# A change to a kernel

A Trainium2 kernel in raw Bass. Each change is traced through the code before it is run; then its result is given, and at the end why.

## The inputs

From the reference program:

~~~python
kernel_name = 'mk_gnn_resnorm_d1_gnn_r8_9b1783'
~~~

The reference program's inputs, by name, type and shape:

~~~text
x: float32 [6250, 256]
src: int32 [106250]
dst: int32 [106250]
edge_weight1: float32 [106250, 1]
L0_gnn_Wq: float32 [256, 256]
L0_gnn_Wk: float32 [256, 256]
L0_gnn_Wv: float32 [256, 256]
L0_gnn_Wp: float32 [256, 256]
L0_gnn_bp: float32 [256]
L0_gnn_ln1_g: float32 [256]
L0_gnn_ln1_b: float32 [256]
L0_gnn_ln2_g: float32 [256]
L0_gnn_ln2_b: float32 [256]
L0_gnn_W1: float32 [256, 1024]
L0_gnn_b1: float32 [1024]
L0_gnn_W2: float32 [1024, 256]
L0_gnn_b2: float32 [256]
~~~

## The kernel

This version passes the check below. Parts that the changes do not touch are left out, as marked.

~~~python
import numpy as np
import concourse.bass as bass
from concourse import mybir
from concourse.alu_op_type import AluOpType as ALU
from contextlib import ExitStack
f32, i32, bf16 = mybir.dt.float32, mybir.dt.int32, mybir.dt.bfloat16
ACT = mybir.ActivationFunctionType
AX = mybir.AxisListType
P = 128
N, DIM, H, HD = 6250, 256, 8, 32
E = 106250
FFN = 4 * DIM
EPS = 1e-5
NT = 125
T_TILES = N // NT
E_TILES = -(-E // P)
STEPS = E_TILES + T_TILES - 1
BLK = 8
BLOCKS = STEPS // BLK
RING = 3
CT = 7
TAB = CT * P
HC = HD + 1
XC = H * HC
KVC = DIM + XC
ROW_FIRST, ROW_LAST = NT, NT + 1
NO_ROW = 127
BIG = 1e30
NQ = P + 1
SENT = 1000000
CH = 5
CHUNKS = T_TILES // CH
XW = CH * NT + 3
XT_COLS = 2 * N + XW - CH * NT
def tables_and_projections(nc, dram, sbuf):
    q_parts, t_acc = sbuf["q_parts"], sbuf["t_acc"]
    with ExitStack() as ctx:
        def sb(name, shape, dt):
            return ctx.enter_context(nc.sbuf_tensor("a_" + name, shape, dt))
        def pb(name, shape, dt):
            return ctx.enter_context(nc.psum_tensor("a_" + name, shape, dt))
        def sem(name):
            return ctx.enter_context(nc.semaphore(name))
# ... lines 44 to 76 left out
        before = sb("before", [P, CT], f32)
        after = sb("after", [P, CT], f32)
# ... lines 79 to 150 left out
        def _(sp):
# ... lines 152 to 158 left out
            def load_chunk(n, chunk):
                sp.dma_start(xc[:, n], xt[:, :, bass.ds(chunk * (CH * NT), XW)]).then_inc(x_in[n], 16)
            load_chunk(0, 0)
            load_chunk(1, 1)
            def store(tile, r, n):
                sp.wait_ge(kv_out, 2 * tile + 6)
                sp.sem_inc(sp_go, 1)
                sp.dma_start(dram["kv"][bass.ds(tile * NT, NT), :], kvst[0:NT, r, :]).then_inc(kv_stored[r], 16)
            with sp.Fori(0, CHUNKS // 2) as k:
                for n in range(2):
# ... lines 169 to 215 left out
        def _(act):
# ... lines 217 to 220 left out
            with act.Fori(0, CHUNKS // 2) as k:
                for m in range(10):
                    r = m % 5
                    act.wait_ge(kv_made, 10 * k + m + 1)
                    act.wait_ge(kv_stored[r], 32 * k + 16 + 16 * (m // 5))
                    nc.scalar.activation(kvst[0:NT, r, 0:DIM], kv_ps[m % 2][0:NT, 0:DIM], ACT.Copy).then_inc(kv_out, 1)
                    nc.scalar.activation(
                        kvst[0:NT, r, DIM:KVC].rearrange("p (h c) -> p h c", c=HC)[:, :, 0:HD],
                        kv_ps[m % 2][0:NT, DIM:2 * DIM].rearrange("p (h c) -> p h c", c=HD), ACT.Copy).then_inc(kv_out, 1)
            for c in range(CT):
                for n, dst in enumerate((idx_t, bias_t)):
                    act.wait_ge(tab_turned, 2 * c + n + 1)
                    nc.scalar.activation(dst[:, c, :], tab_ps[n][:, 0:P], ACT.Copy).then_inc(tab_copied, 1)
            act.wait_ge(tab_copied, 2 * CT)
            act.dma_start(dram["idx"].rearrange("p (c s) -> p c s", c=CT), idx_t[:]).then_inc(tabs_out, 16)
            act.dma_start(dram["bias_t"].rearrange("p (c s) -> p c s", c=CT), bias_t[:]).then_inc(tabs_out, 16)
            with act.Fori(0, CHUNKS // 2) as k:
                def high(p):
                    act.wait_ge(q_made, 5 * k + p + 1)
                    nc.scalar.activation(q_parts[:, bass.ds(10 * k + 2 * p, 2), 0:DIM], q_two[p], ACT.Copy).then_inc(q_hi, 1)
                def middle(p):
                    act.wait_ge(q_rest_ready, 5 * k + p + 1 + 5)
                    nc.scalar.activation(q_parts[:, bass.ds(10 * k + 2 * p, 2), DIM:2 * DIM], q_rest[p],
                                         ACT.Copy).then_inc(q_mid, 1)
                high(0)
                for p in range(1, 5):
# ... lines 247 to 251 left out
        def _(dve):
            done = [0]
            def step(ins):
                done[0] += 1
                ins.then_inc(made, 1)
                dve.wait_ge(made, done[0])
            V = nc.vector
            def split(n):
                step(V.tensor_tensor(wrk[0][:], row[:], row[:], ALU.mult))
                step(V.tensor_copy(hot[:, n, 0], wrk[0][:]))
                step(V.tensor_tensor(hot[:, n, 1], wrk[0][:], hot[:, n, 0], ALU.subtract))
                step(V.tensor_copy(hot[:, n, 2], row[:]))
# ... lines 264 to 319 left out
                def rest(p):
                    dve.wait_ge(q_hi, 5 * k + p + 1)
                    dve.wait_ge(q_lo, 5 * k + p + 1)
                    V.tensor_tensor(q_rest[p], q_two[p], q_parts[:, bass.ds(10 * k + 2 * p, 2), 0:DIM],
                                    ALU.subtract).then_inc(q_rest_ready, 1)
                def low(p):
                    dve.wait_ge(q_mid, 5 * k + p + 1)
                    tiles = bass.ds(10 * k + 2 * p, 2)
                    V.tensor_tensor(q_parts[:, tiles, 2 * DIM:3 * DIM], q_rest[p], q_parts[:, tiles, DIM:2 * DIM],
                                    ALU.subtract).then_inc(q_lo, 1)
                rest(0)
                for p in range(1, 5):
                    rest(p)
                    low(p - 1)
                low(4)
def edge_loop(nc, dram, sbuf):
    q_parts, t_acc = sbuf["q_parts"], sbuf["t_acc"]
    with ExitStack() as ctx:
        def sb(name, shape, dt):
            return ctx.enter_context(nc.sbuf_tensor("b_" + name, shape, dt))
        def pb(name, shape, dt):
            return ctx.enter_context(nc.psum_tensor("b_" + name, shape, dt))
        def sem(name):
            return ctx.enter_context(nc.semaphore(name))
        PE, DVE = mybir.EngineType.PE, mybir.EngineType.DVE
        kv = sb("kv", [P, RING * BLK, KVC], f32)
        pick_t = sb("pick_t", [P, RING, BLK * P], bf16)
        sum_w = sb("sum_w", [P, BLK * P], f32)
        xw = sb("xw", [P, 4, XC], f32)
        prod = sb("prod", [P, 2, 2, DIM], f32)
        lanes = sb("lanes", [P, BLK, XC], f32)
        flat = lanes[:].rearrange("p s c -> p (s c)")
        L = BLK * H
        nq = [flat[0:L, n * 132:n * 132 + NQ] for n in range(RING)]
        fwd = flat[0:L, 400:400 + P]
        seg_max = flat[0:L, 528:528 + P]
        K0, KN = 64, 5
        factors = flat.bitcast(bf16)
        rowf = [factors[K0:K0 + KN, n * BLK * P:(n + 1) * BLK * P] for n in range(RING)]
        modf = factors[K0:K0 + KN, RING * BLK * P:(RING + 1) * BLK * P]
        grid_f = sb("grid_f", [P, P], f32)
        grid = sb("grid", [P, P], bf16)
        idx = sb("idx", [P, RING, BLK], i32)
        bias = sb("bias", [P, RING, BLK], f32)
        tiles = sb("tiles", [1, RING, BLK], i32)
        score = sb("score", [P, RING, L], f32)
        diff = sb("diff", [P, L], f32)
        prob = sb("prob", [P, L], f32)
        one = sb("one", [P, 1], f32)
        ident = sb("ident", [P, P], f32)
        q_ps = [pb(f"q_ps{n}", [P, 2, DIM], f32) for n in range(2)]
        o_ps = [pb(f"o_ps{n}", [P, 512], f32) for n in range(4)]
        hot_ps = pb("hot_ps", [P, 512], f32)
        turn_ps = pb("turn_ps", [P, 512], f32)
        score_t = turn_ps[0:L, 0:P]
        max_e = turn_ps[:, P:P + L]
        consts = sem("consts2")
        rows_set = sem("rows_set")
        grid_in = sem("grid_in")
        grid_ready = sem("grid_ready")
        idx_in = [sem(f"idx_in{n}") for n in range(RING)]
        row_in = [sem(f"row_in{n}") for n in range(RING)]
        bias_in = [sem(f"bias_in{n}") for n in range(RING)]
        tiles_in = [sem(f"tiles_in{n}") for n in range(RING)]
        nq_in = [sem(f"nq_in{n}") for n in range(RING)]
        mod_in = sem("mod_in")
        gathered = [sem(f"gathered{n}") for n in range(RING)]
        kv_free = sem("kv_free")
        pool_go = sem("pool_go")
        pe_go = sem("pe_go")
        dve_go = sem("dve_go")
        sp_go = sem("sp_go")
        hot_made = sem("hot_made")
        hot_used = sem("hot_used")
        q_ready = sem("q_ready")
        prod_done = sem("prod_done")
        reduced = sem("reduced")
        score_ready = sem("score_ready")
        score_turned = sem("score_turned")
        fwd_done = sem("fwd_done")
        max_ready = sem("max_ready")
        max_turned = sem("max_turned")
        diff_ready = sem("diff_ready")
        prob_ready = sem("prob_ready")
        x_ready = sem("x_ready")
        summed = sem("summed")
        acc_done = sem("acc_done")
        cut_copied = sem("cut_copied")
        cut_stored = [sem(f"cut_stored{n}") for n in range(2)]
        max_stored = sem("max_stored")
        block = ctx.enter_context(nc.Block())
        TURNS = BLOCKS // RING
        @block.gpsimd
        def _(pool):
            nc.gpsimd.memset(one[:], 1.0).then_inc(consts, 1)
            nc.gpsimd.memset(ident[:], 0.0).then_inc(consts, 1)
            pool.wait_ge(consts, 2)
            nc.gpsimd.affine_select(out=ident[:], in_=ident[:], compare_op=ALU.not_equal, fill=1.0, base=0,
                                    pattern=[[-1, P]], channel_multiplier=1).then_inc(consts, 1)
            def gather(b, turn, q):
                pool.wait_ge(idx_in[q], 16 * turn + 16)
                pool.sem_inc(pool_go, 1)
                pool.wait_ge(kv_free, b + 1)
                pool.sem_inc(pool_go, 1)
                for j in range(BLK):
                    nc.gpsimd.indirect_dma_start(
                        out=kv[:, q * BLK + j, :], out_offset=None, in_=dram["kv"],
                        in_offset=bass.IndirectOffsetOnAxis(ap=idx[:, q, j:j + 1], axis=0)).then_inc(gathered[q], 16)
            with pool.Fori(0, TURNS) as k:
                for q in range(RING):
                    gather(RING * k + q, k, q)
            for b in range(RING * TURNS, BLOCKS):
                gather(b, TURNS, b % RING)
        @block.sync
        def _(sp):
            def load_idx(b, turn, q):
                sp.wait_ge(gathered[q], BLK * 16 * turn)
                sp.sem_inc(sp_go, 1)
                sp.dma_start(idx[:, q, :], dram["idx"][:, bass.ds(b * BLK, BLK)]).then_inc(idx_in[q], 16)
            def load_tiles(b, q):
                sp.dma_start(tiles[:, q, :], dram["tile"][:, bass.ds(b * BLK, BLK)]).then_inc(tiles_in[q], 16)
            def load_bias(b, q):
                sp.dma_start(bias[:, q, :], dram["bias_t"][:, bass.ds(b * BLK, BLK)]).then_inc(bias_in[q], 16)
            def load_nq(b, q):
                sp.dma_start(nq[q], dram["nq"][bass.ds(b * BLK, BLK), :].unsqueeze(1)
                             .to_broadcast([BLK, H, NQ])).then_inc(nq_in[q], 16)
            def store_max(b):
                sp.wait_ge(max_ready, b + 1)
                sp.sem_inc(sp_go, 1)
                for n, at in enumerate((0, P - 1)):
                    sp.dma_start(dram["cut_max"][n:n + 1, bass.ds(b * L, L)].rearrange("o l -> l o"),
                                 seg_max[:, at:at + 1], allow_slow_non_contiguous=True).then_inc(max_stored, 16)
            def store_cut(b, half):
                sp.wait_ge(cut_copied, BLK * b + 4 * half + 4 + 4)
                sp.sem_inc(sp_go, 1)
                sp.dma_start(dram["cut"][:, bass.ds(b * BLK + 4 * half, 4), :],
                             lanes[ROW_FIRST:ROW_LAST + 1, 4 * half:4 * half + 4, :]).then_inc(cut_stored[half], 16)
            def load_rows(b, q):
                sp.dma_start(rowf[q][0:3, :].rearrange("g (s e) -> g s e", e=P),
                             dram["hot"][0, :, bass.ds(b * BLK, BLK), :]).then_inc(row_in[q], 16)
            def load_mod(b):
                sp.dma_start(modf[0:3, :].rearrange("g (s e) -> g s e", e=P),
                             dram["hot"][1, :, bass.ds(b * BLK, BLK), :]).then_inc(mod_in, 16)
            def slot(b, turn, q):
                if not isinstance(b, int) or b + 3 < BLOCKS:
                    load_idx(b + 3, turn + 1, q)
                if not isinstance(b, int) or b + 3 < BLOCKS:
                    sp.wait_ge(hot_made, 4 * b + 2)
                    sp.sem_inc(sp_go, 1)
                    load_rows(b + 3, q)
                if not isinstance(b, int) or b + 1 < BLOCKS:
                    sp.wait_ge(hot_made, 4 * b + 6)
                    sp.sem_inc(sp_go, 1)
                    load_mod(b + 1)
                if not isinstance(b, int) or b + 2 < BLOCKS:
                    q2 = (q + 2) % RING
                    sp.wait_ge(score_ready, b + 1)
                    sp.sem_inc(sp_go, 1)
                    load_bias(b + 2, q2)
                    sp.wait_ge(max_ready, b + 1)
                    sp.sem_inc(sp_go, 1)
                    load_nq(b + 2, q2)
                if not isinstance(b, int) or b + 3 < BLOCKS:
                    sp.wait_ge(acc_done, BLK * b + 1 + 1)
                    sp.sem_inc(sp_go, 1)
                    load_tiles(b + 3, q)
                store_cut(b, 0)
                if not isinstance(b, int) or b + 1 < BLOCKS:
                    store_max(b + 1)
                store_cut(b, 1)
            sp.dma_start(grid_f[K0:K0 + KN, :], dram["grid"]).then_inc(grid_in, 16)
            for b in range(3):
                load_idx(b, 0, b)
            sp.wait_ge(rows_set, 1)
            for b in range(3):
                load_rows(b, b)
            for b in range(3):
                load_tiles(b, b)
            for b in range(2):
                load_bias(b, b)
                load_nq(b, b)
            load_mod(0)
            store_max(0)
            with sp.Fori(0, TURNS) as k:
                for q in range(RING):
                    slot(RING * k + q, k, q)
            for b in range(RING * TURNS, BLOCKS):
                slot(b, TURNS, b % RING)
            sp.wait_ge(idx_in[RING - 1], 16 * (TURNS + 1))
            sp.wait_ge(row_in[RING - 1], 16 * (TURNS + 1))
            sp.wait_ge(tiles_in[RING - 1], 16 * (TURNS + 1))
            sp.wait_ge(max_stored, 32 * BLOCKS)
            for half in range(2):
                sp.wait_ge(cut_stored[half], 16 * BLOCKS + 16)
        @block.tensor
        def _(pe):
            pe.wait_ge(consts, 3)
            def load_tiles(turn, q, half):
                pe.wait_ge(tiles_in[q], 16 * turn + 16)
                pe.sem_inc(pe_go, 1)
                return nc.values_load_multi_w_load_instructions(
                    tiles[0:1, q, 4 * half:4 * half + 4], engines=[PE], min_val=0, max_val=T_TILES - 1,
                    skip_runtime_bounds_check_because="a count of at most T_TILES - 1 comparisons")[1]
            def pick_q(b, q, pair, tile):
                if pair % 2 == 0:
                    pe.wait_ge(hot_used, (2 if isinstance(b, int) and b == 0 else 4 * b) + pair // 2)
                pe.wait_ge(prod_done, 4 * b + pair + 1)
                for j in (2 * pair, 2 * pair + 1):
                    for part in range(3):
                        last = nc.tensor.matmul(
                            q_ps[pair % 2][:, j % 2, :], pick_t[:, q, j * P:(j + 1) * P],
                            q_parts[:, bass.ds(tile[j % 4], 1), part * DIM:(part + 1) * DIM],
                            start=(part == 0), stop=(part == 2))
                last.then_inc(q_ready, 1)
            def turn_score(b, q):
                pe.wait_ge(score_ready, b + 1)
                pe.sem_inc(pe_go, 1)
                nc.tensor.transpose(score_t, score[:, q, :], ident[:]).then_inc(score_turned, 1)
            def hot_rows(b, turn, q, half, n):
                if half == 0:
                    pe.wait_ge(row_in[q], 16 * turn + 16)
                pe.wait_ge(hot_used, n + 1)
                nc.tensor.matmul(hot_ps[:], grid[K0:K0 + KN, :], rowf[q][:, half * 512:(half + 1) * 512],
                                 start=True, stop=True).then_inc(hot_made, 1)
            def hot_mod(b, half, n):
                if half == 0:
                    pe.wait_ge(mod_in, 16 * b + 16)
                pe.wait_ge(hot_used, n + 1)
                for j in range(4):
                    at = (4 * half + j) * P
                    last = nc.tensor.matmul(hot_ps[:, j * P:(j + 1) * P], modf[:, at:at + P], grid[K0:K0 + KN, :],
                                            start=True, stop=True)
                last.then_inc(hot_made, 1)
            def turn_max(b):
                pe.wait_ge(max_ready, b + 1)
                pe.sem_inc(pe_go, 1)
                nc.tensor.transpose(max_e, seg_max, ident[0:L, 0:L]).then_inc(max_turned, 1)
            def sums(b, j, more):
                if j % 4 == 0:
                    pe.wait_ge(hot_used, 4 * b + (6 if more else 4) + j // 4)
                pe.wait_ge(x_ready, BLK // 2 * b + j // 2 + 1)
                for j in (j, j + 1):
                    pe.wait_ge(cut_copied, BLK * b + j + 1)
                    nc.tensor.matmul(o_ps[j % 4][:, 0:XC], sum_w[:, j * P:(j + 1) * P], xw[:, j % 4, :],
                                     start=True, stop=True).then_inc(summed, 1)
            def slot(b, turn, q, more, more2):
                q1, q2 = (q + 1) % RING, (q + 2) % RING
                t1, t2 = turn + 1 if q >= 2 else turn, turn + 1 if q >= 1 else turn
                n = 4 * b + 6
                if more:
                    tile1 = load_tiles(t1, q1, 1)
                    pick_q(b + 1, q1, 2, tile1)
                if more2:
                    hot_rows(b + 2, t2, q2, 0, n)
                if more:
                    pick_q(b + 1, q1, 3, tile1)
                if more2:
                    hot_rows(b + 2, t2, q2, 1, n + 1)
                sums(b, 0, more)
                sums(b, 2, more)
                if more2:
                    tile2 = load_tiles(t2, q2, 0)
                    pick_q(b + 2, q2, 0, tile2)
                sums(b, 4, more)
                if more:
                    hot_mod(b + 1, 0, n + (2 if more2 else 0))
                    turn_score(b + 1, q1)
                if more2:
                    pick_q(b + 2, q2, 1, tile2)
                sums(b, 6, more)
                if more:
                    turn_max(b + 1)
                    hot_mod(b + 1, 1, n + (3 if more2 else 1))
            pe.wait_ge(grid_ready, 1)
            for b in range(2):
                for half in range(2):
                    hot_rows(b, 0, b, half, 2 * b + half)
            for half in range(2):
                hot_mod(0, half, 4 + half)
            pe.sem_inc(summed, 4)
            for half in range(2):
                tile = load_tiles(0, 0, half)
                for pair in (2 * half, 2 * half + 1):
                    pick_q(0, 0, pair, tile)
            turn_score(0, 0)
            turn_max(0)
            tile = load_tiles(0, 1, 0)
            for pair in range(2):
                pick_q(1, 1, pair, tile)
            with pe.Fori(0, TURNS) as k:
                for q in range(RING):
                    slot(RING * k + q, k, q, True, True)
            for b in range(RING * TURNS, BLOCKS):
                slot(b, TURNS, b % RING, b + 1 < BLOCKS, b + 2 < BLOCKS)
        @block.scalar
        def _(act):
            act.sem_inc(cut_copied, 4)
            act.sem_inc(hot_used, 1)
            for half in range(2):
                act.sem_inc(cut_stored[half], 16)
            act.wait_ge(consts, 3)
            act.wait_ge(grid_in, 16)
            nc.scalar.activation(grid[K0:K0 + KN, :], grid_f[K0:K0 + KN, :], ACT.Copy).then_inc(grid_ready, 1)
            def hot(dst, n):
                act.wait_ge(hot_made, n + 1)
                nc.scalar.activation(dst, hot_ps[:], ACT.Relu, scale=-1.0, bias=one[:]).then_inc(hot_used, 1)
            def hot_rows(q, half, n):
                hot(pick_t[:, q, half * 512:(half + 1) * 512], n)
            def hot_mod(half, n):
                hot(sum_w[:, half * 512:(half + 1) * 512], n)
            def exponential(b):
                act.wait_ge(diff_ready, b + 1)
                nc.scalar.activation(prob[:], diff[:], ACT.Exp).then_inc(prob_ready, 1)
            def copy_cut(b, j):
                act.wait_ge(acc_done, BLK * b + j + 1 + 1)
                if j % 4 == 0:
                    act.wait_ge(cut_stored[j // 4], 16 * b + 16)
                nc.scalar.activation(lanes[96:P, j, :], o_ps[j % 4][96:P, 0:XC], ACT.Copy).then_inc(cut_copied, 1)
            def slot(b, q, more, more2):
                n = 4 * b + 6
                if more2:
                    hot_rows((q + 2) % RING, 0, n)
                    hot_rows((q + 2) % RING, 1, n + 1)
                copy_cut(b, 0)
                copy_cut(b, 1)
                copy_cut(b, 2)
                if more:
                    hot_mod(0, n + (2 if more2 else 0))
                copy_cut(b, 3)
                copy_cut(b, 4)
                if more:
                    hot_mod(1, n + (3 if more2 else 1))
                copy_cut(b, 5)
                if more:
                    exponential(b + 1)
                copy_cut(b, 6)
                copy_cut(b, 7)
            for b in range(2):
                for half in range(2):
                    hot_rows(b, half, 2 * b + half)
            for half in range(2):
                hot_mod(half, 4 + half)
            exponential(0)
            with act.Fori(0, TURNS) as k:
                for q in range(RING):
                    slot(RING * k + q, q, True, True)
            for b in range(RING * TURNS, BLOCKS):
                slot(b, b % RING, b + 1 < BLOCKS, b + 2 < BLOCKS)
        @block.vector
        def _(dve):
            V = nc.vector
            V.memset(factors[K0:K0 + KN, :], 1.0).then_inc(rows_set, 1)
            dve.sem_inc(prod_done, 2)
            dve.sem_inc(reduced, 2)
            dve.sem_inc(kv_free, RING)
            def multiply(b, q, pair):
                dve.wait_ge(reduced, 4 * b + pair + 1)
                dve.wait_ge(q_ready, 4 * b + pair + 1)
                V.tensor_tensor(prod[:, pair % 2], kv[:, q * BLK + 2 * pair:q * BLK + 2 * pair + 2, 0:DIM],
                                q_ps[pair % 2][:], ALU.mult).then_inc(prod_done, 1)
            def reduce(b, q, pair):
                dve.wait_ge(prod_done, 4 * b + pair + 1 + 2)
                V.tensor_reduce(score[:, q, 2 * H * pair:2 * H * (pair + 1)],
                                prod[:, pair % 2].rearrange("p s (h d) -> p (s h) d", d=HD),
                                axis=AX.X, op=ALU.add).then_inc(reduced, 1)
            def finish_score(b, turn, q):
                dve.wait_ge(bias_in[q], 16 * turn + 16)
                dve.wait_ge(reduced, 4 * b + 4 + 2)
                s = score[:, q, :].rearrange("p (s h) -> p s h", h=H)
                V.scalar_tensor_tensor(s, s, float(1.0 / np.sqrt(HD)),
                                       bias[:, q, :].unsqueeze(2).to_broadcast([P, BLK, H]),
                                       ALU.mult, ALU.add).then_inc(score_ready, 1)
            def scan_forward(b, turn, q):
                dve.wait_ge(nq_in[q], 16 * turn + 16)
                dve.wait_ge(score_turned, b + 1)
                V.tensor_tensor_scan(fwd, nq[q][:, 0:P], score_t, -BIG, ALU.add, ALU.max).then_inc(fwd_done, 1)
            def scan_back(b, q, prior):
                dve.wait_ge(fwd_done, b + 1)
                if prior:
                    dve.wait_ge(max_stored, 32 * b)
                    dve.wait_ge(max_turned, b)
                V.tensor_tensor_scan(seg_max[:, ::-1], nq[q][:, 1:NQ][:, ::-1], fwd[:, ::-1], -BIG,
                                     ALU.add, ALU.max).then_inc(max_ready, 1)
            def subtract_max(b, q):
                dve.wait_ge(max_turned, b + 1)
                V.tensor_tensor(diff[:], score[:, q, :], max_e, ALU.subtract).then_inc(diff_ready, 1)
            def slot(b, turn, q, more, more2):
                q1, t1 = (q + 1) % RING, (turn + 1 if q == 2 else turn)
                q2, t2 = (q + 2) % RING, (turn + 1 if q >= 1 else turn)
                dve.wait_ge(tiles_in[q], 16 * turn + 16)
                dve.sem_inc(dve_go, 1)
                tile = nc.values_load_multi_w_load_instructions(
                    tiles[0:1, q, :], engines=[DVE], min_val=0, max_val=T_TILES - 1,
                    skip_runtime_bounds_check_because="a count of at most T_TILES - 1 comparisons")[1]
                def weigh(j):
                    dve.wait_ge(summed, BLK * b + j + 2)
                    ins = V.tensor_tensor(
                        xw[:, j % 4:j % 4 + 2, :].rearrange("p s (h c) -> p s h c", c=HC),
                        kv[:, q * BLK + j:q * BLK + j + 2, DIM:KVC].rearrange("p s (h c) -> p s h c", c=HC),
                        prob[:, j * H:(j + 2) * H].rearrange("p (s h) -> p s h", h=H).unsqueeze(3)
                        .to_broadcast([P, 2, H, HC]), ALU.mult)
                    ins.then_inc(x_ready, 1)
                def accumulate(j):
                    dve.wait_ge(summed, BLK * b + j + 1 + 4)
                    dve.wait_ge(acc_done, BLK * b + j + 1)
                    at = t_acc[:, bass.ds(tile[j], 1), :]
                    V.tensor_tensor(at, at, o_ps[j % 4][:, 0:XC].unsqueeze(1), ALU.add).then_inc(acc_done, 1)
                dve.wait_ge(prob_ready, b + 1)
                weigh(0)
                if more:
                    multiply(b + 1, q1, 2)
                weigh(2)
                if more:
                    reduce(b + 1, q1, 2)
                accumulate(0)
                accumulate(1)
                if more:
                    multiply(b + 1, q1, 3)
                weigh(4)
                if more:
                    reduce(b + 1, q1, 3)
                accumulate(2)
                if more:
                    finish_score(b + 1, t1, q1)
                accumulate(3)
                weigh(6)
                if more:
                    scan_forward(b + 1, t1, q1)
                accumulate(4)
                if more:
                    scan_back(b + 1, q1, True)
                dve.wait_ge(x_ready, BLK // 2 * b + BLK // 2)
                dve.sem_inc(kv_free, 1)
                if more2:
                    dve.wait_ge(gathered[q2], BLK * 16 * t2 + BLK * 16)
                    multiply(b + 2, q2, 0)
                accumulate(5)
                if more:
                    subtract_max(b + 1, q1)
                if more2:
                    reduce(b + 2, q2, 0)
                accumulate(6)
                if more2:
                    multiply(b + 2, q2, 1)
                accumulate(7)
                if more2:
                    reduce(b + 2, q2, 1)
            dve.sem_inc(acc_done, 1)
            dve.wait_ge(gathered[0], BLK * 16)
            for pair in range(4):
                multiply(0, 0, pair)
                reduce(0, 0, pair)
            finish_score(0, 0, 0)
            scan_forward(0, 0, 0)
            scan_back(0, 0, False)
            subtract_max(0, 0)
            dve.wait_ge(gathered[1], BLK * 16)
            for pair in range(2):
                multiply(1, 1, pair)
                reduce(1, 1, pair)
            with dve.Fori(0, TURNS) as k:
                for q in range(RING):
                    slot(RING * k + q, k, q, True, True)
            for b in range(RING * TURNS, BLOCKS):
                slot(b, TURNS, b % RING, b + 1 < BLOCKS, b + 2 < BLOCKS)
VECTORS = ("bp", "ln1_g", "ln1_b", "b2", "ln2_g", "ln2_b")
def merge_cuts(nc, dram, sbuf):
    t_acc = sbuf["t_acc"]
    with ExitStack() as ctx:
        def sb(name, shape, dt):
            return ctx.enter_context(nc.sbuf_tensor("m_" + name, shape, dt))
        def pb(name, shape, dt):
            return ctx.enter_context(nc.psum_tensor("m_" + name, shape, dt))
        def sem(name):
            return ctx.enter_context(nc.semaphore("m_" + name))
        rows = [P] * (CT - 1) + [STEPS - P * (CT - 1)]
        first = sb("first", [P, CT, XC], f32)
        last = sb("last", [P, CT, XC], f32)
        joined = sb("joined", [P, CT, XC], f32)
        maxes = sb("maxes", [P, 2, CT, H], f32)
        flag_row = sb("flag_row", [H, 2, TAB], f32)
        flag_col = sb("flag_col", [P, 4, CT], f32)
        m_first = sb("m_first", [H, TAB], f32)
        m_last = sb("m_last", [H, TAB], f32)
        m_open = sb("m_open", [H, TAB + 1], f32)
        hold_w = sb("hold_w", [H, TAB], f32)
        hold_c = sb("hold_c", [H, TAB], f32)
        m_all = sb("m_all", [H, TAB], f32)
        fac = sb("fac", [H, 4, TAB], f32)
        fac_c = sb("fac_c", [P, 4, CT, H], f32)
        keep = sb("keep", [P, 3, TAB], f32)
        open_t = sb("open_t", [P, 3, TAB + 1], f32)
        whole = sb("whole", [P, CT], f32)
        at_f = sb("at_f", [P, CT], f32)
        spare_i = sb("spare_i", [P, CT], i32)
        spare_f = sb("spare_f", [P, CT], f32)
        ends = sb("ends", [P, CT], f32)
        at_i = sb("at_i", [P, CT], i32)
        sel = sb("sel", [H, XC], f32)
        ident = sb("ident", [P, P], f32)
        small_ps = pb("small_ps", [P, 2, 512], f32)
        wide_ps = [pb(f"wide_ps{n}", [P, 2, 512], f32) for n in range(3)]
        max_in = sem("max_in")
        flag_in = sem("flag_in")
        cut_in = sem("cut_in")
        w_in = sem("w_in")
        consts = sem("consts")
        stored = sem("stored")
        put = sem("put")
# ... lines 829 to 844 left out
        CHK = [(0, P), (P, P), (2 * P, XC - 2 * P)]
        def halves(ps):
            return [(0, 0, 4 * P), (1, 4 * P, STEPS)]
        @block.gpsimd
        def _(pool):
# ... lines 850 to 860 left out
            nc.gpsimd.affine_select(out=sel[:], in_=sel[:], compare_op=ALU.is_ge, fill=0.0, base=0,
                                    pattern=[[1, XC]], channel_multiplier=-HC).then_inc(consts, 1)
            pool.wait_ge(consts, 12)
            nc.gpsimd.affine_select(out=sel[:], in_=sel[:], compare_op=ALU.is_ge, fill=0.0, base=HC - 1,
                                    pattern=[[-1, XC]], channel_multiplier=HC).then_inc(consts, 1)
            pool.wait_ge(stored, 16)
            for c in range(CT):
# ... lines 868 to 899 left out
        def _(pe):
            pe.wait_ge(consts, 13)
            pe.wait_ge(max_in, 16 * 4)
            for n in range(2):
                if n == 1:
                    pe.wait_ge(max_sb, 1)
                for c in range(CT):
                    ins = nc.tensor.transpose(small_ps[0:H, c // 4, (c % 4) * P:(c % 4 + 1) * P], maxes[:, n, c, :], ident[:])
                ins.then_inc(turned, 1)
            pe.wait_ge(fac_made, 4)
            pe.wait_ge(max_sb, 2)
            for n in range(4):
                for c in range(CT):
                    ins = nc.tensor.transpose(small_ps[:, 0, (n * CT + c) * H:(n * CT + c + 1) * H],
                                              fac[:, n, c * P:(c + 1) * P], ident[0:H, 0:H])
            ins.then_inc(fac_turned, 1)
            for g, (f0, fn) in enumerate(CHK):
                for half, s0, s1 in halves(None):
                    ins = nc.tensor.matmul(wide_ps[g][0:fn, half, 0:s1 - s0], sel[:, f0:f0 + fn], fac[:, 1, s0:s1],
                                           start=True, stop=True)
                ins.then_inc(keep_ps, 1)
            pe.wait_ge(u_ready, 1)
            for g, (f0, fn) in enumerate(CHK):
                pe.wait_ge(keep_in, g + 1)
                for c in range(CT):
                    ins = nc.tensor.transpose(wide_ps[g][0:fn, c // 4, (c % 4) * P:(c % 4 + 1) * P],
                                              joined[:, c, f0:f0 + fn], ident[:])
                ins.then_inc(u_turned, 1)
            pe.wait_ge(open_done, 6)
            for c in range(CT):
                if c >= 6:
                    pe.wait_ge(used, c - 5)
                for g, (f0, fn) in enumerate(CHK):
                    ins = nc.tensor.transpose(wide_ps[c % 6 // 2][0:rows[c], c % 2, f0:f0 + fn],
                                              open_t[0:fn, g, c * P:c * P + rows[c]], ident[0:fn, 0:fn])
                ins.then_inc(back, 1)
        @block.scalar
        def _(act):
            for n, buf in enumerate((m_first, m_last)):
                act.wait_ge(turned, n + 1)
                nc.scalar.activation(buf[:, 0:4 * P], small_ps[0:H, 0, :], ACT.Copy)
                nc.scalar.activation(buf[:, 4 * P:TAB], small_ps[0:H, 1, 0:TAB - 4 * P], ACT.Copy)
                act.drain().then_inc(max_sb, 1)
            for n in range(4):
                act.wait_ge(fac_dve, n + 1)
                nc.scalar.activation(fac[:, n, 0:STEPS], fac[:, n, 0:STEPS], ACT.Exp).then_inc(fac_made, 1)
            act.wait_ge(fac_turned, 1)
            nc.scalar.activation(fac_c[:].rearrange("p n c h -> p (n c h)"), small_ps[:, 0, 0:4 * CT * H], ACT.Copy).then_inc(fac_in, 1)
            for g, (f0, fn) in enumerate(CHK):
                act.wait_ge(keep_ps, g + 1)
                for half, s0, s1 in halves(None):
                    ins = nc.scalar.activation(keep[0:fn, g, s0:s1], wide_ps[g][0:fn, half, 0:s1 - s0], ACT.Copy)
                act.drain().then_inc(keep_in, 1)
        @block.vector
        def _(dve):
            V = nc.vector
            done = [0]
            def step(ins):
                done[0] += 1
                ins.then_inc(made, 1)
                dve.wait_ge(made, done[0])
            S = slice(0, STEPS)
# ... lines 962 to 989 left out
            dve.wait_ge(fac_in, 1)
            heads = [P, CT * H, HC]
            def scale(buf, n):
                v = buf[:].rearrange("p c (h d) -> p (c h) d", d=HC)
                return V.tensor_tensor(v, v, fac_c[:, n].rearrange("p c h -> p (c h)").unsqueeze(2).to_broadcast(heads), ALU.mult)
            scale(joined, 0).then_inc(u_ready, 1)
            step(scale(first, 2))
            for g, (f0, fn) in enumerate(CHK):
                dve.wait_ge(u_turned, g + 1)
# ... lines 999 to 1003 left out
            for c in range(CT):
                dve.wait_ge(back, c + 1)
                r = rows[c]
                step(V.tensor_tensor(joined[0:r, c, :].rearrange("p (h d) -> p h d", d=HC),
                                     wide_ps[c % 6 // 2][0:r, c % 2, 0:XC].rearrange("p (h d) -> p h d", d=HC),
                                     fac_c[0:r, 3, c].unsqueeze(2).to_broadcast([r, H, HC]), ALU.mult))
                dve.sem_inc(used, 1)
                V.tensor_tensor(joined[0:r, c, :], joined[0:r, c, :], first[0:r, c, :], ALU.add).then_inc(total_ready, 1)
def node_loop(nc, dram, sbuf, out):
    with ExitStack() as ctx:
        def sb(name, shape, dt):
            return ctx.enter_context(nc.sbuf_tensor("n_" + name, shape, dt))
        def pb(name, shape, dt):
            return ctx.enter_context(nc.psum_tensor("n_" + name, shape, dt))
        def sem(name):
            return ctx.enter_context(nc.semaphore("n_" + name))
        R = 4
        KC, FC = DIM // P, FFN // P
# ... lines 1022 to 1073 left out
        TURNS = (T_TILES - 3) // R
        def turns(eng, slot):
            with eng.Fori(0, TURNS) as k:
                for r in range(R):
                    slot(R * k + r, r, k, 3)
            for t in range(R * TURNS, T_TILES):
                slot(t, t % R, t // R, min(3, T_TILES - 1 - t))
        @block.sync
        def _(sp):
            def load(t, r):
                sp.wait_ge(attn_ready, t - R + 1)
                sp.sem_inc(sp_go, 1)
                sp.dma_start(t_in[:, r], dram["t"][bass.ds(t * NT, NT), :]).then_inc(t_loaded[r], 16)
                sp.wait_ge(x_sums, 2 * (t - R) + 2)
                sp.sem_inc(sp_go, 1)
                sp.dma_start(x_in[:, r], dram["x"][bass.ds(t * NT, NT), :]).then_inc(x_loaded[r], 16)
            def slot(t, r):
                if not isinstance(t, int) or t + 5 < T_TILES:
                    load(t + 5, (r + 1) % R)
                sp.wait_ge(res_ready, t + 1 + 2)
                sp.sem_inc(sp_go, 1)
                sp.dma_start(out[bass.ds(t * NT, NT), :], res[:, r % 2]).then_inc(res_stored[r % 2], 16)
# ... lines 1096 to 1113 left out
            def root(n, count):
                pool.wait_ge(var_ready, count)
                nc.gpsimd.tensor_tensor(rstd[:, n], mv[:, n, 1:2], power[0:NT, :], ALU.pow).then_inc(rstd_ready, 1)
            def add_x(t, r, turn):
                pool.wait_ge(x_loaded[r], 16 * turn + 16)
                pool.sem_inc(pool_go, 1)
                nc.gpsimd.tensor_tensor(x_bp[:, r], x_in[:, r], vec["bp"][0:NT], ALU.add).then_inc(x_sums, 1)
                nc.gpsimd.tensor_tensor(x_b[:, r], x_in[:, r], vec["ln2_b"][0:NT], ALU.add).then_inc(x_sums, 1)
            def add_h1(t, r):
                pool.wait_ge(h1_ready, t + 1)
                pool.sem_inc(pool_go, 1)
                nc.gpsimd.tensor_tensor(h1_b2[:, r], h1[:, r % 2], vec["b2"][0:NT], ALU.add).then_inc(h1_b2_ready, 1)
# ... lines 1126 to 1132 left out
            def slot(t, r, k, ahead):
                if ahead >= 2:
                    root(0, 3 * t + 3)
                    add_h1(t + 2, (r + 2) % R)
                root(1, 3 * t + 2 + min(ahead, 2))
                if ahead >= 3:
                    add_x(t + 3, (r + 3) % R, k + 1 if r >= 1 else k)
                root(2, 3 * t + 3 + min(ahead, 2))
            turns(pool, slot)
        @block.tensor
        def _(pe):
            pe.wait_ge(consts, 3)
            def turn_attn(t, n):
                pe.wait_ge(attn_ready, t + 1)
                pe.wait_ge(attn_copied, t)
                for c in range(KC):
                    ins = nc.tensor.transpose(at_ps[:, c, :], attn[:, n, c * P:(c + 1) * P], ident[0:NT, 0:NT])
                ins.then_inc(attn_turned, 1)
            def project(t, n):
                pe.wait_ge(attn_copied, t + 1)
                for c in range(KC):
                    ins = nc.tensor.matmul(proj_ps, attn_t[:, n, c, :], wp[:, c, :], start=(c == 0), stop=(c == KC - 1))
                ins.then_inc(projected, 1)
            def turn_h1(t, n):
                pe.wait_ge(h1_ready, t + 1)
                for c in range(KC):
                    ins = nc.tensor.transpose(ht_ps[:, c, :], h1[:, n, c * P:(c + 1) * P], ident[0:NT, 0:NT])
                ins.then_inc(h1_turned, 1)
            def up(t, n):
                pe.wait_ge(h1_copied, t + 1)
                for half in range(2):
                    pe.wait_ge(act_done, 2 * t + half + 1)
                    for m in range(4):
                        f = 4 * half + m
                        for c in range(KC):
                            ins = nc.tensor.matmul(up_ps[half][:, m, 0:NT], w1[:, c, f * P:(f + 1) * P], h1_t[:, n, c, :],
                                                   start=(c == 0), stop=(c == KC - 1))
                    ins.then_inc(up_done, 1)
            def down(t, n):
                pe.wait_ge(res_ready, t + 1)
                for f in range(FC):
                    if f % 4 == 0:
                        pe.wait_ge(act_done, 2 * t + f // 4 + 1 + 2)
                    ins = nc.tensor.matmul(down_ps[n], act_t[:, n, f, :], w2[:, f, :], start=(f == 0), stop=(f == FC - 1))
                ins.then_inc(down_done, 1)
            pe.sem_inc(down_done, 2)
            turn_attn(0, 0)
            turn_attn(1, 1)
            project(0, 0)
            def slot(t, r, k, ahead):
                n = r % 2
                turn_h1(t, n)
                if ahead >= 1:
                    project(t + 1, 1 - n)
                up(t, n)
                if ahead >= 2:
                    turn_attn(t + 2, n)
                down(t, n)
            turns(pe, slot)
        @block.scalar
        def _(act):
            def copy_attn(t, n):
                act.wait_ge(attn_turned, t + 1)
                nc.scalar.activation(attn_t[:, n], at_ps, ACT.Copy).then_inc(attn_copied, 1)
            def copy_h1(t, n):
                act.wait_ge(h1_turned, t + 1)
                nc.scalar.activation(h1_t[:, n], ht_ps, ACT.Copy).then_inc(h1_copied, 1)
            def gelu(t, n):
                for half in range(2):
                    act.wait_ge(up_done, 2 * t + half + 1)
                    if half == 0:
                        act.wait_ge(down_done, t + 1)
                    for m in range(4):
                        f = 4 * half + m
                        ins = nc.scalar.activation(act_t[:, n, f, :], up_ps[half][:, m, 0:NT], ACT.Gelu, bias=b1[:, f:f + 1])
                        if m == 3:
                            ins.then_inc(act_done, 1)
            act.sem_inc(act_done, 2)
            copy_attn(0, 0)
            copy_attn(1, 1)
            def slot(t, r, k, ahead):
                n = r % 2
                copy_h1(t, n)
                gelu(t, n)
                if ahead >= 2:
                    copy_attn(t + 2, n)
            turns(act, slot)
        @block.vector
        def _(dve):
            V = nc.vector
            L_STEPS, F_STEPS = 4, 7
            def divide(t, r, turn):
                n = r % 2
                dve.wait_ge(t_loaded[r], 16 * turn + 16)
                dve.wait_ge(attn_ready, t)
                v = t_in[:, r].rearrange("p (h c) -> p h c", c=HC)
                V.tensor_scalar(rden[:], v[:, :, HD], 1e-30, None, ALU.max).then_inc(made, 1)
                dve.wait_ge(made, 2 * t + 1)
# ... lines 1231 to 1236 left out
            def moments(buf, n, made_, base):
                dve.wait_ge(made_, base)
                V.bn_stats(stat[:, n], buf).then_inc(made_, 1)
                dve.wait_ge(made_, base + 1)
                dve.sem_inc(dve_go, 1)
                V.bn_aggr(mv[:, n], stat[:, n]).then_inc(made_, 1)
                dve.wait_ge(made_, base + 2)
                V.tensor_scalar(mv[:, n, 1:2], mv[:, n, 1:2], EPS, None, ALU.add).then_inc(var_ready, 1)
            def centre(buf, n, g):
                return V.scalar_tensor_tensor(buf, buf, mv[:, n, 0:1], vec[g][0:NT], ALU.subtract, ALU.mult)
            def first_norm(t, r):
                n = r % 2
                b = L_STEPS * t
                dve.wait_ge(x_sums, 2 * t + 1)
                dve.wait_ge(projected, t + 1)
                V.tensor_tensor(y[:], proj_ps, x_bp[:, r], ALU.add).then_inc(made2, 1)
                moments(y[:], 0, made2, b + 1)
                centre(y[:], 0, "ln1_g").then_inc(made2, 1)
                dve.wait_ge(made2, b + 4)
                dve.wait_ge(rstd_ready, t + 1 if isinstance(t, int) and t < 2 else 3 * t - 3)
                V.scalar_tensor_tensor(h1[:, n], y[:], rstd[:, 0], vec["ln1_b"][0:NT], ALU.mult, ALU.add).then_inc(h1_ready, 1)
# ... lines 1258 to 1281 left out
            def slot(t, r, k, ahead):
                if ahead >= 2:
                    first_norm(t + 2, (r + 2) % R)
                if ahead >= 3:
                    divide(t + 3, (r + 3) % R, k + 1 if r >= 1 else k)
                dve.wait_ge(res_stored[r % 2], 16 * (2 * k + r // 2) + 16)
                finish(t, r, 3 * t + 2 + min(ahead, 2))
            turns(dve, slot)
def build(nc, dram, out):
    def scratch(name, shape, dt):
        dram[name] = nc.dram_tensor("d_" + name, shape, dt, kind="Internal").ap()
    scratch("kv", [N, KVC], f32)
    scratch("loc", [TAB + 2, P], f32)
    scratch("nq", [TAB, NQ], f32)
# ... lines 1296 to 1303 left out
    with nc.sbuf_tensor("t_acc", [P, T_TILES, XC], f32) as t_acc:
        sbuf = {"t_acc": t_acc}
        with nc.sbuf_tensor("q_parts", [P, T_TILES, 3 * DIM], bf16) as q_parts:
# ... lines 1307 to 1309 left out
        with ExitStack() as ctx:
            for n, shape in (("Wp", [P, DIM // P, DIM]), ("W1", [P, DIM // P, FFN]), ("W2", [P, FFN // P, DIM]),
                             ("b1", [P, FFN // P]), *((v, [P, DIM]) for v in VECTORS)):
                sbuf[n] = ctx.enter_context(nc.sbuf_tensor("w_" + n, shape, f32))
            merge_cuts(nc, dram, sbuf)
            node_loop(nc, dram, sbuf, out)
def kernel(**inputs):
# ... lines 1317 to 1320 left out
    def rows(v, fill):
        v = v.reshape(-1)
        return np.concatenate([v, np.full(TAB * P - E, fill, v.dtype)]).reshape(TAB, P)
# ... lines 1324 to 1333 left out
    dram = {n: nc.dram_tensor("in_" + n, v.shape, mybir.dt.from_np(v.dtype), kind="ExternalInput").ap()
            for n, v in arrays.items()}
    out = nc.dram_tensor("out", (N, DIM), f32, kind="ExternalOutput").ap()
# ... lines 1337 to 1340 left out
~~~

## The check

Each version is built for the chip and then run in the instruction-level simulator with its race detector on. The run must end, and the outputs must be finite and agree with the reference within bounds. A version can fail by a data race, a semaphore race, a deadlock, NaN or inf, wrong values, a read of memory that it has not written, or a refusal by the build. The simulator fills memory that was never written with NaN and refuses most reads of bytes that still belong to an earlier tile.

## Change 1, to the kernel above

~~~diff
--- before.py
+++ after.py
@@ -402,6 +402,7 @@
         diff_ready = sem("diff_ready")
         prob_ready = sem("prob_ready")
         x_ready = sem("x_ready")
+        x_act_ready = sem("x_act_ready")
         summed = sem("summed")
         acc_done = sem("acc_done")
         cut_copied = sem("cut_copied")
@@ -557,8 +558,11 @@
             def sums(b, j, more):
                 if j % 4 == 0:
                     pe.wait_ge(hot_used, 4 * b + (6 if more else 4) + j // 4)
-                pe.wait_ge(x_ready, BLK // 2 * b + j // 2 + 1)
+                if j != 4:
+                    pe.wait_ge(x_ready, 3 * b + {0: 1, 2: 2, 6: 3}[j])
                 for j in (j, j + 1):
+                    if j in (4, 5):
+                        pe.wait_ge(x_act_ready, 2 * b + j - 3)
                     pe.wait_ge(cut_copied, BLK * b + j + 1)
                     nc.tensor.matmul(o_ps[j % 4][:, 0:XC], sum_w[:, j * P:(j + 1) * P], xw[:, j % 4, :],
                                      start=True, stop=True).then_inc(summed, 1)
@@ -635,13 +639,23 @@
                 if j % 4 == 0:
                     act.wait_ge(cut_stored[j // 4], 16 * b + 16)
                 nc.scalar.activation(lanes[96:P, j, :], o_ps[j % 4][96:P, 0:XC], ACT.Copy).then_inc(cut_copied, 1)
+            def weigh(b, q, j):
+                for h in range(H):
+                    ins = nc.scalar.activation(xw[:, j % 4, h * HC:(h + 1) * HC],
+                                               kv[:, q * BLK + j, DIM + h * HC:DIM + (h + 1) * HC],
+                                               ACT.Copy, scale=prob[:, j * H + h:j * H + h + 1])
+                ins.then_inc(x_act_ready, 1)
             def slot(b, q, more, more2):
                 n = 4 * b + 6
                 if more2:
                     hot_rows((q + 2) % RING, 0, n)
                     hot_rows((q + 2) % RING, 1, n + 1)
+                act.wait_ge(prob_ready, b + 1)
+                act.wait_ge(summed, BLK * b + 2 + 4)
+                weigh(b, q, 4)
                 copy_cut(b, 0)
                 copy_cut(b, 1)
+                weigh(b, q, 5)
                 copy_cut(b, 2)
                 if more:
                     hot_mod(0, n + (2 if more2 else 0))
@@ -735,7 +749,6 @@
                 accumulate(1)
                 if more:
                     multiply(b + 1, q1, 3)
-                weigh(4)
                 if more:
                     reduce(b + 1, q1, 3)
                 accumulate(2)
@@ -748,7 +761,8 @@
                 accumulate(4)
                 if more:
                     scan_back(b + 1, q1, True)
-                dve.wait_ge(x_ready, BLK // 2 * b + BLK // 2)
+                dve.wait_ge(x_ready, 3 * b + 3)
+                dve.wait_ge(x_act_ready, 2 * b + 2)
                 dve.sem_inc(kv_free, 1)
                 if more2:
                     dve.wait_ge(gathered[q2], BLK * 16 * t2 + BLK * 16)
~~~

### Trace

1. The hunks in order.
   - Hunk 1 adds semaphore `x_act_ready`.
   - Hunk 2 changes PE `sums`: `x_ready` now counts 3 per block, is skipped at j=4, and matmuls 4 and 5 wait on `x_act_ready`.
   - Hunk 3 adds ACT `weigh(b, q, j)`: eight Copy activations per j, reading `kv` and `prob` and writing `xw[:, j % 4]`. It is called for j=4 and j=5, with new waits on `prob_ready` and `summed`.
   - Hunk 4 removes DVE `weigh(4)`, which made lanes 4 and 5.
   - Hunk 5 changes the wait before `kv_free` to `x_ready` 3b+3 and `x_act_ready` 2b+2.

2. Sizes and semaphore. E_TILES=831, STEPS=880, BLOCKS=110 and TURNS=36, so the loop runs b=0..107 and the tail runs 108 and 109. `x_act_ready` ends at 220 and is incremented by ACT only. `x_ready` ends at 330 and is incremented by DVE only. No wait on either can be met by increments from two engines. The edge phase lists a few dozen semaphores.

3. PE counts. DVE calls weigh(0), weigh(2), weigh(6), one increment each. The waits are 3b+1, 3b+2 and 3b+3.
   - b=0 gives 1, 2, 3; b=50 gives 151, 152, 153; b=109 gives 328, 329, 330. Each value is the increment of the weigh that makes that pair.
   - `sums` is called with 0, 2, 4, 6, and under `if j != 4` the dictionary is never asked for 4.
   - For j=4 and j=5, `2 * b + j - 3` gives 2b+1 and 2b+2: at b=0 that is 1 and 2, at b=109 it is 219 and 220. ACT increments once per `weigh`, 4 before 5, so the values match.

4. Does ACT overwrite `xw` too early? `summed` starts at 4 by `pe.sem_inc(summed, 4)`. After matmul j of block b it is 8b+5+j.
   - ACT waits for `BLK * b + 2 + 4` = 8b+6, which is matmul 1 of this block. Matmuls 0 and 1 read slots 0 and 1, exactly those that weigh(4) and weigh(5) write. At b=0 that is 6; at b=109 it is 878.
   - DVE weigh(0) of block b+1 rewrites slots 0 and 1 after `summed` 8b+10, which is matmul 5 of block b, and matmul 5 waited on `x_act_ready`.
   - DVE weigh(6) writes slots 2 and 3 only.
   All write-after-read and write-after-write pairs on `xw` are ordered.

5. Does the increment on the eighth activation cover the other seven? `ins.then_inc(x_act_ready, 1)` hangs on h=7. The Trainium skill's PSUM page says that ScalarE's queue is strict FIFO and that an engine-attached update fires on that instruction's completion. The eight are equal in shape, [128, 33], with the same operand forms. `gelu` in the printed node loop likewise signals only its fourth activation to PE and passes the detector. `merge_cuts` uses `act.drain()` for pairs of unequal length, which leaves a small doubt, but nothing here lets an earlier equal-sized activation finish after a later one.

6. Who writes what ACT reads? `prob` is written by `exponential(b)` on ACT in slot b-1, or before the loop for b=0. The new wait `prob_ready` b+1 covers that same-engine read-after-write.
   `kv` for block b comes from gathers. ACT has no wait on `gathered`, so is the read ordered? `exponential(b)` waited for `diff_ready` b+1, raised by `subtract_max(b)`. DVE passed `dve.wait_ge(gathered[q2], BLK * 16 * t2 + BLK * 16)` for block b in slot b-2, earlier in its program. For blocks 0 and 1 the waits on `gathered[0]` and `gathered[1]` stand before the loop and precede those subtractions. The gather is therefore ordered before ACT's read through DVE.

7. Release of `kv` and `prob`. `kv_free` rises after `x_ready` 3b+3 and `x_act_ready` 2b+2, so both engines' reads are over before `gather(b + 3)`, which waits `kv_free` b+4 (initial 3, plus b+1).
   `exponential(b+1)` overwrites `prob` after `diff_ready` b+2. `subtract_max(b+1)` follows that same pair of DVE waits, so DVE weigh(6) and ACT weigh(5) have both finished reading.

8. Is the arithmetic the same? The old lane took `kv[:, q*BLK+j, DIM:KVC]` as (h c) with c=33, times `prob[:, j*H+h]`. The new slice is `DIM + h*HC : DIM + (h+1)*HC` with scale `prob[:, j*H+h : j*H+h+1]`, and 8*33=264=XC is covered with no gap. All tiles are fp32. The skill's ScalarE page gives `func(scale * in + bias)` and allows a per-partition scale pointer from SBUF. With Copy and no bias this is a product in fp32, with no table error. Operand legality is sound: unit-step SBUF slices, 128 partitions, fixed indices and no PSUM operand.

9. Can ACT's new wait make a cycle? In slot b ACT first does hot_rows n and n+1, then waits for PE matmul 1.
   - PE order: pick_q pair 2, hot_rows, pick_q pair 3, hot_rows, sums(b,0). Pair 3 needs `prod_done` 4(b+1)+4; with the initial 2 that is multiply(b+1,1), done in DVE slot b-1. Both hot_rows precede ACT's new wait.
   - sums(b,0) needs `hot_used` 4b+6, which is sum_w half 0 made in ACT slot b-1, and `cut_copied` 8b+1 and 8b+2, which are copy_cut(b-1,4) and (b-1,5). It also needs DVE weigh(0), which needs matmul 5 of b-1 and `prob_ready`. None of these sits behind the new wait.

10. Onwards from there.
    - ACT weigh(4), then copy_cut(b,0) and (b,1) need accumulate(0) and (1), which need matmuls 0 and 1, and `cut_stored[0]` 16b+16, SP's store of b-1. Then weigh(5).
    - PE before sums(b,4): sums(b,2), then pick_q(b+2, pair 0), which needs `hot_used` 4b+8 (hot_rows n, already issued) and multiply(b+1,2).
    - Matmul 4 needs weigh(4) and copy_cut(b,0). Matmul 5 needs copy_cut(b,1) and weigh(5). ACT's next items, copy_cut(b,2) and hot_mod(0), come after weigh(5), and PE issues hot_mod only after sums(b,4), so the order agrees.
    - DVE accumulate(4) waits for matmul 4, and the `x_act_ready` wait needs only accumulate(0) and (1), already past.
    No cycle appears.

11. Removed block on DVE. weigh(4) carried `summed` 8b+6; accumulate(1) just before already waits for 8b+6. Its neighbours multiply(b+1,3) and reduce(b+1,3) are now adjacent, and reduce waits `prod_done` 4(b+1)+6, which is that multiply's own increment.

12. Tail. At b=108 `more2` is false, so ACT starts at `prob_ready` 109 and `summed` 870. PE gets there through pairs 2 and 3 of block 109, which need DVE multiplies already done in slot 107. At b=109 PE needs `hot_used` 440 for half 0: hot_mod index 438 gives 1+439=440. `prob_ready` 110 comes from slot 108. Nothing hangs.

13. Weighing. No fault was found. The riskiest new access is ACT's read of `kv` without its own gather wait. It is closed at the start by the chain `gathered` → DVE → `diff_ready` → `exponential`, and at the end by `dve.wait_ge(x_act_ready, 2 * b + 2)` before `kv_free`. The remaining doubt is the single increment on the eighth activation. The forecast is that the version passes.

Verdict before the run: it passes the check (chance of passing: 89 in 100).

### Result

The version passed the check.

## Why change 1 passed

A near version failed with a data race:

~~~text
RaceCondition: Single-core race (core 0)
READ(b_xw) without proper synchronization with prior op WRITE(b_xw) which is DVE instruction #122, but this READ is only synchronized with DVE instructions through #120.
Prior Instruction I-3363 : DVE TensorTensor wait:S[summed]>=R[DVE_tmp_3360] out=[dt.float32@b_xw_set+528:[[1056, 128], [1, 528]]] in=[dt.float32@b_kv_set+1296:[[12480, 128], [520, 2], [1, 264]], dt.float32@b_prob_set+16:[[64, 128], [1, 16], [0, 33]]] op=AluOpType.mult  update:S[x_ready]++1
[cut]
~~~

From that version to this one:

~~~diff
--- before.py
+++ after.py
@@ -560,5 +560,5 @@
                     pe.wait_ge(hot_used, 4 * b + (6 if more else 4) + j // 4)
                 if j != 4:
-                    pe.wait_ge(x_ready, 3 * b + (j + 3) // 3)
+                    pe.wait_ge(x_ready, 3 * b + {0: 1, 2: 2, 6: 3}[j])
                 for j in (j, j + 1):
                     if j in (4, 5):
~~~

The place that could most easily break is the renumbering of `x_ready`. DVE now raises it three times a block, after weigh(0), weigh(2) and weigh(6), while `sums` is still called with j = 0, 2, 4, 6. The line that keeps it right is `pe.wait_ge(x_ready, 3 * b + {0: 1, 2: 2, 6: 3}[j])`: each matmul pair whose lanes DVE still makes (j = 0, 2, 6) waits for the increment of the weigh that wrote its `xw` slots.

The near version differs only there. `(j + 3) // 3` gives 1, 1 and 3 for j = 0, 2, 6, so the pair at j = 2 waits only for 3b+1, which weigh(0) meets. Nothing else before matmuls 2 and 3 orders them after weigh(2). The message names this: the unsynchronised DVE write is to `b_xw` at +528, which is 2 × 264, slot 2, and its `b_prob` operand starts at +16, which is 2 × 8. That is weigh(2), #122, while the read is covered only through #120, likely weigh(0).

The original kernel had `BLK // 2 * b + j // 2 + 1`, which is 4b+2 at j = 2. The lanes moved to ACT are held by `x_act_ready`, 2b+1 and 2b+2. The deciding rule comes from the code: where a semaphore wait is to order a read after its producer, the count must reach an increment that covers the producer, such as its own or that of a later compute instruction of its engine.

The trace in hindsight. The forecast was right. Step 3 decided it: it matched 3b+1, 3b+2 and 3b+3 to the three weighs, the very count that the near version got wrong at j = 2.

Step 10 is false where it says the `x_act_ready` wait "needs only accumulate(0) and (1)". weigh(5) also sits behind `cut_stored[0]` 16b+16 in copy_cut(b,0), SP's store of block b-1, and behind `hot_made`, `prob_ready` and `summed`. The first part of that step lists the store; no cycle follows.

Step 5 partly rests on an inference about the earlier seven activations. The pass shows that the checker accepts one increment on the eighth; for the chip it settles nothing.

To carry over. When part of a producer's work moves to another engine, recompute for every consumer index which increment of the old semaphore its wait now reaches, and check that this increment covers the instruction that wrote the slot it reads, such as its own or that of a later compute instruction of its engine.
